# Rescheduling the prologue loads and the per-patch interleaving of table copies, expert products and patch finishing in a fused deformable-conv and mixture-of-experts kernel

A Trainium2 kernel in raw Bass, reviewed for correctness before it was run.

## The reference

~~~python
import numpy as np
import jax
import jax.numpy as jnp
def _softmax(x, axis=-1):
    return jax.nn.softmax(x, axis=axis)
def _gelu(x):
    return jax.nn.gelu(x, approximate=True)
def _silu(x):
    return jax.nn.silu(x)
def _sigmoid(x):
    return jax.nn.sigmoid(x)
def _layernorm(x, axis=-1, eps=1e-5):
    m = jnp.mean(x, axis=axis, keepdims=True)
    v = jnp.var(x, axis=axis, keepdims=True)
    return (x - m) / jnp.sqrt(v + eps)
def _scatter_add(tgt, idx, src, axis=0):
    return tgt.at[idx].add(src)
def _segment_sum(src, seg, n):
    return jax.ops.segment_sum(src, seg, n)
kernel_name = 'mk_conv_preact_d2_conv_nchw256_d92bb9'
def setup_inputs(seed: int = 0):
    np.random.seed(seed)
    _w = jnp.asarray
    def _rec_inputs():
        import jax
        import jax.numpy as jnp
        _gk = jax.random.key(seed)
        x = -0.0002144 + 1 * jax.random.normal(jax.random.fold_in(_gk, 1), (4, 256, 80, 80), jnp.float32)
        return x
    x = _rec_inputs()
    def _L0_conv_setup():
        import jax, jax.numpy as jnp
        import numpy as np
        from jax import lax
        K = 3
        def _offset_conv(x, w_off):
            return lax.conv_general_dilated(x, w_off, window_strides=(1, 1), padding=((1, 1), (1, 1)), dimension_numbers=('NCHW', 'OIHW', 'NCHW'))
        def _deform_conv(x, offsets, w_deform):
            B, C, H, W = x.shape
            KK = K * K
            off = offsets.reshape(B, KK, 2, H, W)
            dy, dx = (off[:, :, 0], off[:, :, 1])
            kgy = (jnp.arange(K) - 1).repeat(K).astype(x.dtype)
            kgx = jnp.tile(jnp.arange(K) - 1, K).astype(x.dtype)
            base_y = jnp.arange(H, dtype=x.dtype)[:, None]
            base_x = jnp.arange(W, dtype=x.dtype)[None, :]
            py = base_y[None, None] + kgy[None, :, None, None] + dy
            px = base_x[None, None] + kgx[None, :, None, None] + dx
            y0 = jnp.floor(py)
            x0 = jnp.floor(px)
            wy1 = py - y0
            wy0 = 1.0 - wy1
            wx1 = px - x0
            wx0 = 1.0 - wx1
            def gather(yf, xf):
                valid = (yf >= 0) & (yf <= H - 1) & (xf >= 0) & (xf <= W - 1)
                yi = jnp.clip(yf, 0, H - 1).astype(jnp.int32)
                xi = jnp.clip(xf, 0, W - 1).astype(jnp.int32)
                v = jax.vmap(lambda xb, yb, xb2: xb[:, yb, xb2])(x, yi, xi)
                return v * valid[:, None].astype(x.dtype)
            val = (wy0 * wx0)[:, None] * gather(y0, x0) + (wy0 * wx1)[:, None] * gather(y0, x0 + 1) + (wy1 * wx0)[:, None] * gather(y0 + 1, x0) + (wy1 * wx1)[:, None] * gather(y0 + 1, x0 + 1)
            Cout = w_deform.shape[0]
            wk = w_deform.reshape(Cout, C, KK)
            return jnp.einsum('bckhw,ock->bohw', val, wk)
        key = jax.random.key(seed)
        k1, k2, k3 = jax.random.split(key, 3)
        B, C, H, W = (4, 256, 80, 80)
        Cout = 256
        x = jax.random.normal(k1, (B, C, H, W), dtype=jnp.float32)
        w_off = jax.random.normal(k2, (2 * K * K, C, K, K), dtype=jnp.float32) * 0.01
        w_deform = jax.random.normal(k3, (Cout, C, K, K), dtype=jnp.float32) * 0.05
        return {'x': x, 'w_off': w_off, 'w_deform': w_deform}
    _L0_conv_all = _L0_conv_setup()
    _L0_conv_in = {k: v for k, v in _L0_conv_all.items() if k in ('w_off', 'w_deform', )}
    del _L0_conv_all
    def _L1_conv_setup():
        import jax, jax.numpy as jnp
        import numpy as np
        B, C1, C2, H, W = (8, 256, 256, 80, 80)
        E, S = (4, 1)
        key = jax.random.key(seed)
        k1, k2, k3, k4 = jax.random.split(key, 4)
        x = jax.random.normal(k1, (B, C1, H, W), dtype=jnp.float32)
        Wr = jax.random.normal(k2, (C1, E), dtype=jnp.float32) * 0.02
        We = jax.random.normal(k3, (E, C1, C2), dtype=jnp.float32) * 0.02
        Ws = jax.random.normal(k4, (S, C1, C2), dtype=jnp.float32) * 0.02
        return {'x': x, 'Wr': Wr, 'We': We, 'Ws': Ws, 'top_k': 1}
    _L1_conv_all = _L1_conv_setup()
    _L1_conv_in = {k: v for k, v in _L1_conv_all.items() if k in ('Wr', 'We', 'Ws', )}
    del _L1_conv_all
    return {
        "x": x,
        "L0_conv_w_off": _L0_conv_in["w_off"],
        "L0_conv_w_deform": _L0_conv_in["w_deform"],
        "L1_conv_Wr": _L1_conv_in["Wr"],
        "L1_conv_We": _L1_conv_in["We"],
        "L1_conv_Ws": _L1_conv_in["Ws"],
    }
def reference(x, L0_conv_w_off, L0_conv_w_deform, L1_conv_Wr, L1_conv_We, L1_conv_Ws):
    import jax
    import jax.numpy as jnp
    def _L0_conv_ref(x, w_off, w_deform):
        import jax, jax.numpy as jnp
        import numpy as np
        from jax import lax
        K = 3
        def _offset_conv(x, w_off):
            return lax.conv_general_dilated(x, w_off, window_strides=(1, 1), padding=((1, 1), (1, 1)), dimension_numbers=('NCHW', 'OIHW', 'NCHW'))
        def _deform_conv(x, offsets, w_deform):
            B, C, H, W = x.shape
            KK = K * K
            off = offsets.reshape(B, KK, 2, H, W)
            dy, dx = (off[:, :, 0], off[:, :, 1])
            kgy = (jnp.arange(K) - 1).repeat(K).astype(x.dtype)
            kgx = jnp.tile(jnp.arange(K) - 1, K).astype(x.dtype)
            base_y = jnp.arange(H, dtype=x.dtype)[:, None]
            base_x = jnp.arange(W, dtype=x.dtype)[None, :]
            py = base_y[None, None] + kgy[None, :, None, None] + dy
            px = base_x[None, None] + kgx[None, :, None, None] + dx
            y0 = jnp.floor(py)
            x0 = jnp.floor(px)
            wy1 = py - y0
            wy0 = 1.0 - wy1
            wx1 = px - x0
            wx0 = 1.0 - wx1
            def gather(yf, xf):
                valid = (yf >= 0) & (yf <= H - 1) & (xf >= 0) & (xf <= W - 1)
                yi = jnp.clip(yf, 0, H - 1).astype(jnp.int32)
                xi = jnp.clip(xf, 0, W - 1).astype(jnp.int32)
                v = jax.vmap(lambda xb, yb, xb2: xb[:, yb, xb2])(x, yi, xi)
                return v * valid[:, None].astype(x.dtype)
            val = (wy0 * wx0)[:, None] * gather(y0, x0) + (wy0 * wx1)[:, None] * gather(y0, x0 + 1) + (wy1 * wx0)[:, None] * gather(y0 + 1, x0) + (wy1 * wx1)[:, None] * gather(y0 + 1, x0 + 1)
            Cout = w_deform.shape[0]
            wk = w_deform.reshape(Cout, C, KK)
            return jnp.einsum('bckhw,ock->bohw', val, wk)
        offsets = _offset_conv(x, w_off)
        return _deform_conv(x, offsets, w_deform)
    def _L1_conv_ref(x, Wr, We, Ws, top_k):
        import jax, jax.numpy as jnp
        import numpy as np
        B, C1, C2, H, W = (8, 256, 256, 80, 80)
        E, S = (4, 1)
        b, c, h, w = x.shape
        n = b * h * w
        t = x.transpose(0, 2, 3, 1).reshape(n, c)
        probs = jax.nn.softmax(t @ Wr, axis=-1)
        vals, idx = jax.lax.top_k(probs, top_k)
        wts = vals / jnp.sum(vals, axis=-1, keepdims=True)
        gate = jnp.zeros_like(probs).at[jnp.arange(n)[:, None], idx].set(wts)
        y = jnp.einsum('nc,ecd->end', t, We)
        routed = jnp.einsum('ne,end->nd', gate, y)
        shared = jnp.einsum('nc,scd->nd', t, Ws) / Ws.shape[0]
        out = (routed + shared).reshape(b, h, w, -1).transpose(0, 3, 1, 2)
        return out
    def _gn(v, G=32, eps=1e-5):
        B_, C_, H_, W_ = v.shape
        g = v.reshape(B_, G, C_ // G, H_, W_)
        m = jnp.mean(g, axis=(2, 3, 4), keepdims=True)
        s = jnp.var(g, axis=(2, 3, 4), keepdims=True)
        return ((g - m) / jnp.sqrt(s + eps)).reshape(v.shape)
    def _ln_c(v, eps=1e-6):
        m = jnp.mean(v, axis=1, keepdims=True)
        s = jnp.var(v, axis=1, keepdims=True)
        return (v - m) / jnp.sqrt(s + eps)
    def _ln_t(v, eps=1e-5):
        m = jnp.mean(v, axis=-1, keepdims=True)
        s = jnp.var(v, axis=-1, keepdims=True)
        return (v - m) / jnp.sqrt(s + eps)
    def _to_tokens(v):
        B_, C_, H_, W_ = v.shape
        return v.reshape(B_, C_, H_ * W_).transpose(0, 2, 1)
    def _from_tokens(t, like):
        B_, C_, H_, W_ = like.shape
        return t.transpose(0, 2, 1).reshape(B_, C_, H_, W_)
    x = x + _L0_conv_ref(_gn(x), L0_conv_w_off, L0_conv_w_deform)
    x = x + _L1_conv_ref(_gn(x), L1_conv_Wr, L1_conv_We, L1_conv_Ws, 1)
    return x
_drawn_inputs = setup_inputs
def setup_inputs(seed=0):
    import zlib
    import numpy as np
    out = dict(_drawn_inputs(seed))
    spreads = {}
    factors = {}
    for name, (base, spread) in spreads.items():
        noise = np.random.default_rng([zlib.crc32(name.encode()), seed]).standard_normal(out[name].shape)
        drawn = base * np.exp(spread * noise) if base else spread * noise
        out[name] = jnp.asarray(drawn.astype(out[name].dtype))
    for name, factor in factors.items():
        out[name] = (out[name] * factor).astype(out[name].dtype)
    return out
~~~

## The kernel before

This version passed the check below.

Parts that the change does not touch are left out, as marked.

~~~python
from contextlib import ExitStack
import concourse.bass as bass
from concourse import mybir
F32 = mybir.dt.float32
BF16 = mybir.dt.bfloat16
I32 = mybir.dt.int32
U32 = mybir.dt.uint32
ALU = mybir.AluOpType
ACT = mybir.ActivationFunctionType
AX = mybir.AxisListType
P = 128
IMAGES, CH, SIDE = 4, 256, 80
HALVES = CH // P
TAPS = 9
PATCH = 16
STRIPS = SIDE // PATCH
COLS = SIDE // PATCH
TILES = 2
PIX = PATCH * PATCH
STRIP_PIX = PATCH * SIDE
STRIP_TILES = COLS * TILES
EXPERTS = 4
OFFS = 2 * TAPS
GROUP = 8
RIM = 2
WIDE = SIDE + 2 * RIM
ENTRIES = (SIDE + 2 * RIM - 1) * WIDE
TROW = 112
TURNS = WIDE * PATCH // TROW
CHUNK = 2
CHUNKS = TURNS // CHUNK
PAIRS = COLS * TAPS
UNITS = PAIRS * TILES
RING = 9
STRIP_RING = STRIPS + 1
QUADS = 4
PART_ROUNDS = -(-TAPS * HALVES // QUADS)
CHUNK_SLOTS = 6
PART_SLOTS = PART_ROUNDS + 2
STAT_PIX = 320
STAT_PIECES = SIDE * SIDE // STAT_PIX
PREP = 15
STAGE = 3 * HALVES
EPS = 1e-5
SETS = 3
START = 1
# ... lines 47 to 55 left out
STEPS = [Step(b) for b in range(-2, IMAGES + 1)]
# ... lines 57 to 75 left out
GN_A, GN_B, GN_C = 4, 4, 3
GN_OPS = GN_A + GN_B + GN_C
def build(nc, x, w_offset, w_deform, w_router, w_expert, w_shared, ident, group_mean, position,
          strip_row, first_wins, sum_parts, out):
    chain_of = gn_chains()
    tables = [nc.dram_tensor(f"table{b}", [ENTRIES, 2 * CH], F32, kind="Internal") for b in range(IMAGES)]
    with ExitStack() as ctx:
        def sb(name, shape, dt=F32):
            return ctx.enter_context(nc.sbuf_tensor(name, shape, dt))
        def pb(name, shape):
            return ctx.enter_context(nc.psum_tensor(name, shape, F32))
        def sem(name):
            return ctx.enter_context(nc.semaphore(name))
# ... lines 89 to 179 left out
        ROUTE = 5
        ZEROED = 7
        CONSTS = 8
        started = {
            "sync": [(table_out[0], 16), (table_out[1], 16), (out_stored, 16)],
            "scalar": [(val_ready, 1), (part_copied, 1), (table_copied, 1)],
            "tensor": [(conv_done, 1), (mask_done, 1), (moe_done, 1)],
            "vector": [(x1_done, 1), (xm_ready, 1), (out_ready, 1), (prepped, 1)],
        }
# ... lines 189 to 191 left out
        def reuse(n, l):
            return n if isinstance(l, int) and l == 0 else n - 1
        spare = corners[:, :, :].rearrange("p u (b h n) -> p (u b) h n", b=2, h=HALVES)
        def expert_buffers(final, j):
# ... lines 196 to 198 left out
            return (spare[:, EXPERTS * n, :, :], [spare[:, EXPERTS * n + e, :, :] for e in range(1, EXPERTS)],
                    [p_turn[0], p_turn[1], p_table_bank][n][:, P:512], [p_moe, p_acc[0], p_acc[1]][n])
        strip_odd = x1[:, STRIP_RING - 2:STRIP_RING, :, :, :].rearrange("p q h r c -> p (q h r c)")[
            :, 0:HALVES * (PATCH + 2) * WIDE].rearrange("p (h r c) -> p h r c", h=HALVES, c=WIDE)
        strip_bufs = [strip, strip_odd]
        part_bufs = [part[:, :], val[:, 0, 0, :]]
        table_banks = [p_table, p_moe[:, :].rearrange("p (i c) -> p i c", i=CHUNK)]
        part_banks = [p_part, p_acc[0]]
        offs_banks = [p_turn[n][:, 0:STRIP_TILES * OFFS] for n in range(2)]
        def by_expert_mask(bank):
            return bank.bitcast(BF16).rearrange("p (e n) -> p e n", e=EXPERTS - 1)
        block = ctx.enter_context(nc.Block())
        @block.sync
        def _(sp):
            start(sp, "sync")
            sp.dma_start(idn[:, :], ident).then_inc(consts_in, 16)
            sp.dma_start(gmean[:, :], group_mean).then_inc(consts_in, 16)
            sp.dma_start(posc[:, :, :], position).then_inc(consts_in, 16)
            sp.dma_start(srow[:, :], strip_row).then_inc(consts_in, 16)
            sp.dma_start(order[:, :, :], first_wins).then_inc(consts_in, 16)
            sp.dma_start(wrt[:, :, :], w_router).then_inc(consts_in, 16)
            sp.dma_start(pick[:, :], sum_parts).then_inc(consts_in, 16)
            sp.wait_ge(zeroed, ZEROED)
            sp.dma_start(woff[:, :, 0:OFFS], w_offset).then_inc(consts_in, 16)
            def load_x(image, i):
                sp.dma_start(xin[:, :, 1 + PATCH * i:1 + PATCH * (i + 1), :].rearrange("p h r c -> p h (r c)"),
                             x[image, :, :, STRIP_PIX * i:STRIP_PIX * (i + 1)].rearrange("h p n -> p h n")
                             ).then_inc(x_in[i], 16)
            def rims():
                zeros = strip[0:WIDE, 0, :, :].rearrange("p r c -> p (r c)")
                for t in tables:
                    last = ENTRIES - WIDE
                    sp.dma_start(t[0:WIDE, :], zeros[:, 0:2 * CH]).then_inc(rim_out, 16)
                    sp.dma_start(t[WIDE:2 * WIDE, 0:CH], zeros[:, 0:CH]).then_inc(rim_out, 16)
                    sp.dma_start(t[last - WIDE:last, CH:2 * CH], zeros[:, 0:CH]).then_inc(rim_out, 16)
                    sp.dma_start(t[last:ENTRIES, :], zeros[:, 0:2 * CH]).then_inc(rim_out, 16)
            def strip_body(step, s, last):
                if step.sample is not None:
                    q = STRIPS * step.sample + s
                    if step.expert is not None:
                        sp.wait_ge(out_stored, 16 * START + (q - STRIPS) * 16)
                    sp.dma_start(x1[:, bass.ds(q % STRIP_RING, 1), :, :, :].rearrange("p o h r c -> p (o h) (r c)"),
                                 x[step.sample, :, :, bass.ds(STRIP_PIX * s, STRIP_PIX)].rearrange("h p n -> p h n")
                                 ).then_inc(resid_in, 16)
                if step.only_table:
                    if s > 0:
                        sp.wait_ge(staged, STAGE * (s + 1))
                        for i in range(s - 1, STRIPS if last else s):
                            load_x(step.refill, i)
                elif last and step.refill is not None:
                    if step.table is not None:
                        sp.wait_ge(staged, STAGE * STRIPS * (step.table + 1))
                    for i in range(STRIPS):
                        if step.sample is not None:
                            sp.wait_ge(conv_done, START + PAIRS * (STRIPS * step.sample + s) + 2 * i + 1)
                        load_x(step.refill, i)
                if step.table is not None:
                    t = tables[step.table]
                    for c in range(CHUNKS):
                        sp.wait_ge(table_copied, START + CHUNKS * (STRIPS * step.table + s) + c + 1)
                        f = (PATCH * s + RIM) * WIDE + TROW * CHUNK * c
                        src = turned[:, c % 2, :, :]
                        sp.dma_start(t[bass.ds(f, TROW * CHUNK), 0:CH].rearrange("(i p) c -> p i c", p=TROW),
                                     src).then_inc(table_out[c % 2], 16)
                        sp.dma_start(t[bass.ds(f - WIDE, TROW * CHUNK), CH:2 * CH].rearrange("(i p) c -> p i c", p=TROW),
                                     src).then_inc(table_out[c % 2], 16)
                if step.expert is not None:
                    q = STRIPS * step.expert + s
                    sp.wait_ge(out_ready, START + COLS * (q + 1))
                    sp.dma_start(out[step.expert, :, :, bass.ds(STRIP_PIX * s, STRIP_PIX)].rearrange("h p n -> p h n"),
                                 x1[:, bass.ds(q % STRIP_RING, 1), :, :, :].rearrange("p o h r c -> p (o h) (r c)")
                                 ).then_inc(out_stored, 16)
            for i, step in enumerate(STEPS):
                each_strip(sp, step, lambda s, first, last: strip_body(step, s, last))
                if step.only_refill:
                    rims()
# ... lines 275 to 279 left out
        def _(pool):
            nc.gpsimd.memset(strip[:, :, :, :], 0.0).then_inc(zeroed, 1)
            nc.gpsimd.memset(xin[:, :, 0:1, :], 0.0).then_inc(zeroed, 1)
            nc.gpsimd.memset(xin[:, :, SIDE + 1:SIDE + 2, :], 0.0).then_inc(zeroed, 1)
            nc.gpsimd.memset(shift_below[:, :, :], 0.0).then_inc(zeroed, 1)
            nc.gpsimd.memset(zero[:, :], 0.0).then_inc(zeroed, 1)
# ... lines 286 to 307 left out
            for step in STEPS:
                if step.sample is not None:
                    pool.wait_ge(prepped, START + PREP * STRIPS * (step.sample + 1))
                    pool.wait_ge(rim_out, 16 * 4 * IMAGES)
                    for half in range(2):
                        pool.wait_ge(table_out[half], 16 * START + 16 * CHUNKS * STRIPS * (step.sample + 1))
                    each_strip(pool, step, lambda s, first, last: strip_body(step, s, last))
        @block.scalar
        def _(act):
            start(act, "scalar")
            act.wait_ge(zeroed, ZEROED)
            def scale_corner(q, l):
                j, k = divmod(l % PAIRS, TAPS)
                for t in range(TILES):
                    local = TILES * (l % PAIRS) + t
                    act.wait_ge(gathered[local % RING], 16 * (UNITS // RING * (q + l // PAIRS) + local // RING + 1))
                    c = corners[:, local % RING, 0:CH]
                    nc.scalar.activation(c, c, ACT.Identity, bias=zero[:, 0:1],
                                         scale=weight[j][:, t, k, 0:1]).then_inc(scaled, 1)
            def copy_val(q, l):
                n = PAIRS * q + l
                act.wait_ge(unit_free, RING + TILES * (n + 1))
                act.wait_ge(conv_done, START + reuse(n, l % PAIRS))
                b = l % PAIRS % 2
                nc.scalar.activation(val[:, b, :, :].rearrange("p h n -> p (h n)"), p_turn[b][:, :],
                                     ACT.Copy).then_inc(val_ready, 1)
            def stage(s, piece, edge_row, strip=strip):
# ... lines 335 to 337 left out
                if piece == 0:
                    nc.scalar.activation(strip[:, h, 1:1 + PATCH, cols], xin[:, h, bass.ds(PATCH * s + 1, PATCH), :],
                                         ACT.Identity, bias=shift_x[:, h:h + 1], scale=sc).then_inc(staged, 1)
                elif piece == 1:
                    bias = zero[:, 0:1] if edge_row else shift_x[:, h:h + 1]
                    nc.scalar.activation(strip[:, h, 0:1, cols], xin[:, h, bass.ds(PATCH * s, 1), :],
                                         ACT.Identity, bias=bias, scale=sc).then_inc(staged, 1)
                else:
                    nc.scalar.activation(strip[:, h, 1 + PATCH:2 + PATCH, cols],
                                         xin[:, h, bass.ds(PATCH * (s + 1) + 1, 1), :], ACT.Identity,
                                         bias=shift_below[:, bass.ds(s, 1), h], scale=sc).then_inc(staged, 1)
            def normalize_patch(q, j, final):
                g = COLS * q + j
# ... lines 351 to 359 left out
                for h in range(HALVES):
# ... lines 361 to 365 left out
                    ).then_inc(xn_ready, 1)
            def copy_part(g, bank, to):
                act.wait_ge(part_done, g + 1)
                nc.scalar.activation(to, bank[:, 0:PIX], ACT.Copy).then_inc(part_copied, 1)
            def copy_chunk(q, c, bank):
                act.wait_ge(table_turned, CHUNKS * q + c + 1)
                act.wait_ge(table_out[c % 2], 16 * START + 16 * 2 * (CHUNKS // 2 * q + c // 2))
                nc.scalar.activation(turned[:, c % 2, :, :], bank[0:TROW, :, :], ACT.Copy).then_inc(table_copied, 1)
            def first_table_body(i, step, s, last):
                for j in range(COLS):
                    g = COLS * s + j
                    copy_part(g, part_banks[g % 2], part_bufs[g % 2])
                    copy_chunk(s, j, table_banks[j % 2])
                    if not last:
                        if j == 0:
                            act.wait_ge(part_done, COLS * s)
                            act.wait_ge(table_turned, CHUNKS * s)
                        for piece in [(0,), (1, 2), (3,), (4, 5), ()][j]:
                            stage(s + 1, piece, False, strip_bufs[(s + 1) % 2])
                copy_chunk(s, CHUNKS - 1, table_banks[(CHUNKS - 1) % 2])
                if last:
                    gn_take_root(chain_of[i, "x"])
                    act.wait_ge(gn_dve, GN_OPS * (chain_of[i, "x"] + 1))
                    act.wait_ge(offs_done, STRIPS * (step.table + 1))
                    for piece in range(STAGE):
                        stage(0, piece, True)
            def gn_take_root(chain):
                act.wait_ge(gn_dve, GN_OPS * chain + GN_A + GN_B)
                nc.scalar.activation(root[:, :], gvar[:, :], ACT.Sqrt).then_inc(gn_root, 1)
            def final_body(step, s, last):
                for j in range(COLS - 2 if last else COLS):
                    normalize_patch(STRIPS * step.expert + s, j + 2, True)
            def strip_body(i, step, s, last):
                if step.only_expert:
                    final_body(step, s, last)
                    return
                if step.only_table:
                    first_table_body(i, step, s, last)
                    return
                for j in range(COLS):
                    for k in range(TAPS):
                        l = TAPS * j + k
                        if step.sample is not None:
                            q = STRIPS * step.sample + s
                            if not (last and l + 1 >= PAIRS):
                                copy_val(q, l + 1)
                            if not (last and l + 3 >= PAIRS):
                                scale_corner(q, l + 3)
                        if step.table is not None and l < CHUNK_SLOTS * CHUNKS and l % CHUNK_SLOTS == 1:
                            copy_chunk(STRIPS * step.table + s, l // CHUNK_SLOTS, p_table)
                        if step.table is not None and l < PART_SLOTS * COLS and l % PART_SLOTS == PART_ROUNDS:
                            copy_part(COLS * (STRIPS * step.table + s) + l // PART_SLOTS, p_part, part[:, :])
                        if step.expert is not None and k == 6 and not (last and j == COLS - 1):
                            normalize_patch(STRIPS * step.expert + s, j + 1, False)
                        if j == COLS - 1:
                            if last and step.refill is not None:
                                if k == 5:
                                    gn_take_root(chain_of[i, "x"])
                                if k == 8:
                                    act.wait_ge(gn_dve, GN_OPS * (chain_of[i, "x"] + 1))
                                    if step.table is not None:
                                        act.wait_ge(offs_done, STRIPS * (step.table + 1))
                                    else:
                                        act.wait_ge(rim_out, 16 * 4 * IMAGES)
                                    for piece in range(STAGE):
                                        stage(0, piece, True)
                            elif not last and step.table is not None and 2 <= k < 2 + STAGE:
                                act.wait_ge(offs_done, STRIPS * step.table + s + 1)
                                stage(s + 1, k - 2, False)
            for i, step in enumerate(STEPS):
                if step.sample is not None:
# ... lines 437 to 440 left out
                    copy_val(STRIPS * step.sample, 0)
                if step.expert is not None:
                    act.wait_ge(gn_dve, GN_OPS * (chain_of[i - 1, "x1"] + 1))
                    for j in range(2 if step.only_expert else 1):
                        normalize_patch(STRIPS * step.expert, j, step.only_expert)
                each_strip(act, step, lambda s, first, last: strip_body(i, step, s, last))
                if step.sample is not None:
                    if step.sample + 1 < IMAGES:
# ... lines 449 to 452 left out
        def _(pe):
            start(pe, "tensor")
            pe.wait_ge(consts_in, 16 * CONSTS)
            def turn_pair(q, l):
                n = PAIRS * q + l
# ... lines 458 to 466 left out
            def conv_pair(q, l):
# ... lines 468 to 472 left out
                for m in range(HALVES):
                    for h in range(HALVES):
                        mm = nc.tensor.matmul(p_acc[j % 2][:, PIX * m:PIX * (m + 1)],
                                              wdef[:, HALVES * k + h, P * m:P * (m + 1)], val[:, l % 2, h, :],
                                              start=(k == 0 and h == 0 and m == 0), stop=(k == TAPS - 1),
                                              skip_group_check=True)
                mm.then_inc(conv_done, 1)
            def part_round(j, i, strip, bank):
                for kh in range(QUADS * i, min(QUADS * (i + 1), TAPS * HALVES)):
# ... lines 482 to 514 left out
            def table_turn(q, c):
                pe.wait_ge(table_copied, START + CHUNKS * q + c)
                turn_chunk(c, strip, p_table)
            def first_table_body(i, step, s, last):
                pe.wait_ge(staged, STAGE * (s + 1))
                for j in range(COLS + 1):
                    g = COLS * s + j
# ... lines 522 to 526 left out
                    if j < CHUNKS:
                        if CHUNKS * s + j >= 2:
                            pe.wait_ge(table_copied, START + CHUNKS * s + j - 1)
                        turn_chunk(j, strip_bufs[s % 2], table_banks[j % 2])
                    if j > 0:
# ... lines 532 to 550 left out
            def spread_masks(g, j, final):
                masks = by_expert_mask(expert_buffers(final, j % COLS)[2])
                pe.wait_ge(routed, ROUTE * (g + 1))
                for e in range(1, EXPERTS):
                    for t in range(TILES):
                        mm = nc.tensor.transpose(masks[:, e - 1, P * t:P * (t + 1)],
                                                 mask[:, t, e:e + 1].to_broadcast([P, P]), idn_bf[:, :])
                mm.then_inc(mask_done, 1)
            def expert_products(g, j, e, final):
                every, own, _, bank = expert_buffers(final, j)
                if e == 0:
                    pe.wait_ge(xn_ready, HALVES * (g + 1))
                    pe.wait_ge(out_ready, START + (g - 1 if final else g))
                else:
                    pe.wait_ge(xm_ready, START + (EXPERTS - 1) * g + e)
                for m in range(HALVES):
                    for h in range(HALVES):
                        pixels = own[e - 1][:, h, :] if e else every[:, h, :]
                        mm = nc.tensor.matmul(bank[:, PIX * m:PIX * (m + 1)],
                                              wexp[:, HALVES * e + h, P * m:P * (m + 1)], pixels,
                                              start=(e == 0 and h == 0 and m == 0), stop=(e == EXPERTS - 1),
                                              skip_group_check=True)
                mm.then_inc(moe_done, 1)
            def expert_part(q, j, k, last):
                g = COLS * q + j
                if k == 0:
                    expert_products(g, j, 0, False)
                if k == 1:
                    spread_masks(g, j, False)
                if k == 3:
                    expert_products(g, j, 1, False)
                if k == 5:
                    expert_products(g, j, 2, False)
                if k == 7:
                    if not (last and j == COLS - 1):
                        logits(g + 1, j + 1, False)
                    expert_products(g, j, 3, False)
            def final_body(step, s, last):
                for j in range(COLS):
                    g = COLS * (STRIPS * step.expert + s) + j
                    ahead = not (last and j == COLS - 1)
                    if ahead:
                        logits(g + 1, j + 1, True)
# ... lines 594 to 599 left out
            def strip_body(i, step, s, last):
                if step.only_expert:
                    final_body(step, s, last)
                    return
                if step.only_table:
                    first_table_body(i, step, s, last)
                    return
                if step.table is not None:
                    q = STRIPS * step.table + s
                    pe.wait_ge(staged, STAGE * (q + 1))
                    pe.wait_ge(prepped, START + PREP * q)
                for j in range(COLS):
                    for k in range(TAPS):
                        l = TAPS * j + k
                        if step.sample is not None:
                            q = STRIPS * step.sample + s
                            if not (last and l + 1 >= PAIRS):
                                turn_pair(q, l + 1)
                            conv_pair(q, l)
                        if step.table is not None and j < COLS - 1:
                            q = STRIPS * step.table + s
                            if l % CHUNK_SLOTS == 0:
                                table_turn(q, l // CHUNK_SLOTS)
                            if l < PART_SLOTS * COLS:
                                offset_part(q, l)
                        if step.expert is not None:
                            expert_part(STRIPS * step.expert + s, j, k, last)
                        if last and step.refill is not None and l == TAPS * (COLS - 1) + 4:
                            done = 0 if step.table is None else CHUNKS * STRIPS * (step.table + 1)
                            gn_group_sums(chain_of[i, "x"], done)
            for i, step in enumerate(STEPS):
                if step.sample is not None:
                    if step.sample == 0:
                        pe.wait_ge(weights_in, 16 * 3)
                        pe.wait_ge(consts_made, 3)
                    turn_pair(STRIPS * step.sample, 0)
                if step.expert is not None:
                    logits(COLS * STRIPS * step.expert, 0, step.only_expert)
                if step.only_expert:
                    spread_masks(COLS * STRIPS * step.expert, 0, True)
                each_strip(pe, step, lambda s, first, last: strip_body(i, step, s, last))
                if step.sample is not None:
                    tables_done = CHUNKS * STRIPS * min(step.sample + 2, IMAGES)
                    gn_group_sums(chain_of[i, "x1"], tables_done)
        @block.vector
        def _(dve):
            start(dve, "vector")
            dve.wait_ge(consts_in, 16 * CONSTS)
            nc.vector.tensor_copy(idn_bf[:, :], idn[:, :]).then_inc(consts_made, 1)
            def blend(q, l):
                n = PAIRS * q + l
                l = l % PAIRS
                j, k = divmod(l, TAPS)
                for c in range(1, 4):
                    for t in range(TILES):
                        unit = (TILES * l + t) % RING
                        if c == 1:
                            dve.wait_ge(scaled, TILES * n + t + 1)
                        else:
                            dve.wait_ge(blended, 6 * n + 2 * (c - 2) + t + 1)
                        acc = corners[:, unit, 0:CH]
                        nc.vector.scalar_tensor_tensor(
                            out=acc, in0=corners[:, unit, CH * c:CH * (c + 1)], scalar=weight[j][:, t, k, c:c + 1],
                            in1=acc, op0=ALU.mult, op1=ALU.add).then_inc(blended, 1)
            def finish_patch(q, s, j):
                g = COLS * q + j
                dve.wait_ge(conv_done, START + TAPS * (g + 1))
                if j == 0:
                    dve.wait_ge(resid_in, 16 * (q + 1))
                at = x1[:, bass.ds(q % STRIP_RING, 1), :, :, PATCH * j:PATCH * (j + 1)].rearrange(
                    "p o h r c -> p (o h) r c")
                nc.vector.tensor_tensor(at, p_acc[j % 2][:, :].rearrange("p (h r c) -> p h r c", h=HALVES, c=PATCH),
                                        at, ALU.add).then_inc(x1_done, 1)
                dve.wait_ge(x1_done, START + g + 1)
                for h in range(HALVES):
                    nc.vector.bn_stats(stat_x1[:, h, bass.ds(COLS * s + j, 1), :],
                                       x1[:, bass.ds(q % STRIP_RING, 1), h, :, PATCH * j:PATCH * (j + 1)]
                                       .rearrange("p o r c -> p (o r) c")).then_inc(x1_stats, 1)
            def prepare(q, s, op, offs=p_offs):
# ... lines 679 to 715 left out
                ins.then_inc(prepped, 1)
            def route(g):
                logits = p_logits.rearrange("p (t e) -> p t e", e=EXPERTS)
                best = top[:, :].rearrange("p (t o) -> p t o", o=1).to_broadcast([P, TILES, EXPERTS])
# ... lines 720 to 730 left out
            def mask_pixels(g, j, e, final):
# ... lines 732 to 737 left out
                nc.vector.tensor_tensor(own[e - 1], every[:, :, :],
                                        by_expert_mask(masks)[:, e - 1:e, :].to_broadcast([P, HALVES, PIX]),
                                        ALU.mult).then_inc(xm_ready, 1)
            def finish_output(q, j, final):
                g = COLS * q + j
                products = expert_buffers(final, j)[3]
# ... lines 744 to 746 left out
                nc.vector.tensor_tensor(at, products[:, :].rearrange("p (h r c) -> p h r c", h=HALVES, c=PATCH),
                                        at, ALU.add).then_inc(out_ready, 1)
            def x_stat(image, n):
                i, rest = divmod(n, HALVES * STRIP_PIX // STAT_PIX)
                h, c = divmod(rest, STRIP_PIX // STAT_PIX)
                dve.wait_ge(x_in[i], 16 * (image + 1))
                rows = STAT_PIX // SIDE
                at = 1 + PATCH * i + rows * c
                nc.vector.bn_stats(stat_x[:, h, STRIP_PIX // STAT_PIX * i + c, :],
                                   xin[:, h, at:at + rows, :].rearrange("p r c -> p (r c)")).then_inc(x_stats, 1)
            def gn_before(chain, stats):
                base = GN_OPS * chain
# ... lines 759 to 764 left out
            def gn_middle(chain):
                base = GN_OPS * chain + GN_A
                dve.wait_ge(gn_sums, chain + 1)
                nc.vector.tensor_copy(gmv[:, :, :].rearrange("p h v -> p (h v)"), p_table[:, 0, 0:2 * HALVES]).then_inc(gn_dve, 1)
                dve.wait_ge(gn_dve, base + 1)
                nc.vector.tensor_tensor(gsq[:, :], gmv[:, :, 0], gmv[:, :, 0], ALU.mult).then_inc(gn_dve, 1)
# ... lines 771 to 796 left out
            def first_table_body(i, step, s, last):
# ... lines 798 to 801 left out
                if last:
                    dve.wait_ge(x_stats, HALVES * STAT_PIECES * (step.refill + 1))
                    gn_before(chain_of[i, "x"], stat_x)
                dve.wait_ge(prepped, START + PREP * s)
# ... lines 806 to 810 left out
            def strip_body(i, step, s, first, last):
                if step.only_expert:
                    final_body(step, s, last)
                    return
# ... lines 815 to 817 left out
                for j in range(COLS):
                    for k in range(TAPS):
                        l = TAPS * j + k
                        if step.sample is not None and l == 0 and not first:
                            finish_patch(STRIPS * step.sample + s - 1, s - 1, COLS - 1)
                        if step.sample is not None and not (last and l + 2 >= PAIRS):
                            blend(STRIPS * step.sample + s, l + 2)
                        if step.table is not None and j == COLS - 1:
                            ops = 4 if last else 2
                            for op in range(ops * k, min(ops * (k + 1), PREP)):
                                prepare(STRIPS * step.table + s, s, op)
                        if step.expert is not None:
                            q = STRIPS * step.expert + s
                            if k == 2 or k == 3 or k == 5:
                                mask_pixels(COLS * q + j, j, (k + 1) // 2, False)
                            if k == 8:
                                if not (last and j == COLS - 1):
                                    route(COLS * q + j + 1)
                                finish_output(q, j, False)
                        if last and step.refill is not None:
                            if TAPS + 2 <= l < TAPS + 2 + 20:
                                for n in range(2 * (l - TAPS - 2), 2 * (l - TAPS - 2) + 2):
                                    x_stat(step.refill, n)
                            if l == TAPS * (COLS - 1) + 3:
                                dve.wait_ge(x_stats, HALVES * STAT_PIECES * (step.refill + 1))
                                gn_before(chain_of[i, "x"], stat_x)
                            if l == TAPS * (COLS - 1) + 5:
                                gn_middle(chain_of[i, "x"])
                            if l == TAPS * (COLS - 1) + 7:
                                gn_after(chain_of[i, "x"], scale_x, shift_x, True)
                        if step.sample is not None and k == 0 and j:
                            finish_patch(STRIPS * step.sample + s, s, j - 1)
            for i, step in enumerate(STEPS):
                if step.sample == 0:
                    blend(0, 0)
                    blend(0, 1)
                if step.expert is not None:
                    route(COLS * STRIPS * step.expert)
                if step.only_expert:
                    for e in range(1, EXPERTS):
                        mask_pixels(COLS * STRIPS * step.expert, 0, e, True)
                each_strip(dve, step, lambda s, first, last: strip_body(i, step, s, first, last))
                if step.only_refill:
                    dve.wait_ge(weights_in, 16 * 3)
                    by_expert = wexp[:, :, :].rearrange("p (e h) n -> p e (h n)", e=EXPERTS)
                    nc.vector.tensor_tensor(by_expert[:, 1:EXPERTS, :], by_expert[:, 1:EXPERTS, :],
                                            by_expert[:, 0:1, :].to_broadcast([P, EXPERTS - 1, HALVES * CH]),
                                            ALU.subtract).then_inc(consts_made, 1)
                    dve.wait_ge(consts_made, 2)
                    nc.vector.tensor_tensor(wexp[:, 0:HALVES, :].rearrange("p h n -> p (h n)"),
                                            wexp[:, 0:HALVES, :].rearrange("p h n -> p (h n)"),
                                            xm[:, 0, :, :].rearrange("p h n -> p (h n)"), ALU.add).then_inc(consts_made, 1)
                if step.sample is not None:
                    finish_patch(STRIPS * step.sample + STRIPS - 1, STRIPS - 1, COLS - 1)
                    dve.wait_ge(x1_stats, HALVES * COLS * STRIPS * (step.sample + 1))
                    more = step.sample + 1 < IMAGES
                    gn_before(chain_of[i, "x1"], stat_x1)
                    if more:
                        blend(STRIPS * (step.sample + 1), 0)
                    gn_middle(chain_of[i, "x1"])
                    if more:
                        blend(STRIPS * (step.sample + 1), 1)
                    gn_after(chain_of[i, "x1"], scale_x1, shift_x1, False)
def kernel(x, L0_conv_w_off, L0_conv_w_deform, L1_conv_Wr, L1_conv_We, L1_conv_Ws):
    import numpy as np
# ... lines 883 to 886 left out
    tap = np.arange(TAPS)[None, None, :]
    py = (tile % TILES) * 8 + p[:, None, None] // PATCH + tap // 3 - 1
    px = (tile // TILES) * PATCH + p[:, None, None] % PATCH + tap % 3 - 1
    position = np.stack([np.broadcast_to(a, (P, STRIP_TILES, TAPS)) for a in (py, px)], 1)
    position = position.reshape(P, 2, STRIP_TILES * TAPS).astype(np.float32)
    strip_row = np.broadcast_to(np.arange(STRIPS) * PATCH, (P, STRIPS)).astype(np.float32)
    ident = np.eye(P, dtype=np.float32)
    group_mean = np.kron(np.eye(P // GROUP), np.full((GROUP, GROUP), 1 / GROUP)).astype(np.float32)
    sum_parts = np.tile(np.eye(P // QUADS, OFFS), (QUADS, 1)).astype(np.float32)
# ... lines 896 to 911 left out
    args = [nc.dram_tensor(f"{name}_dram", a.shape, mybir.dt.from_np(a.dtype), kind="ExternalInput").ap()
            for name, a in arrays.items()]
    out = nc.dram_tensor("out_dram", (IMAGES, HALVES, P, SIDE * SIDE), F32, kind="ExternalOutput").ap()
# ... lines 915 to 918 left out
~~~

## The change

The change shortens the start-up and removes stalls in the steady loop. The first strip of image 0 is loaded ahead of the constants, and VectorE no longer waits for constants before taking statistics. ScalarE evacuates the table and offset banks before its sampling work in each slot. The last addition for an expert patch moves from slot 8 to slot 0 of the next patch, with the first expert product and the convolution's patch finish moved one slot later to match.

~~~diff
--- before.py
+++ after.py
@@ -210,21 +210,24 @@
         block = ctx.enter_context(nc.Block())
         @block.sync
         def _(sp):
             start(sp, "sync")
+            def load_x(image, i):
+                sp.dma_start(xin[:, :, 1 + PATCH * i:1 + PATCH * (i + 1), :].rearrange("p h r c -> p h (r c)"),
+                             x[image, :, :, STRIP_PIX * i:STRIP_PIX * (i + 1)].rearrange("h p n -> p h n")
+                             ).then_inc(x_in[i], 16)
+            load_x(0, 0)
             sp.dma_start(idn[:, :], ident).then_inc(consts_in, 16)
             sp.dma_start(gmean[:, :], group_mean).then_inc(consts_in, 16)
             sp.dma_start(posc[:, :, :], position).then_inc(consts_in, 16)
             sp.dma_start(srow[:, :], strip_row).then_inc(consts_in, 16)
             sp.dma_start(order[:, :, :], first_wins).then_inc(consts_in, 16)
             sp.dma_start(wrt[:, :, :], w_router).then_inc(consts_in, 16)
             sp.dma_start(pick[:, :], sum_parts).then_inc(consts_in, 16)
+            for i in range(1, STRIPS):
+                load_x(0, i)
             sp.wait_ge(zeroed, ZEROED)
             sp.dma_start(woff[:, :, 0:OFFS], w_offset).then_inc(consts_in, 16)
-            def load_x(image, i):
-                sp.dma_start(xin[:, :, 1 + PATCH * i:1 + PATCH * (i + 1), :].rearrange("p h r c -> p h (r c)"),
-                             x[image, :, :, STRIP_PIX * i:STRIP_PIX * (i + 1)].rearrange("h p n -> p h n")
-                             ).then_inc(x_in[i], 16)
             def rims():
                 zeros = strip[0:WIDE, 0, :, :].rearrange("p r c -> p (r c)")
                 for t in tables:
                     last = ENTRIES - WIDE
@@ -244,14 +247,12 @@
                     if s > 0:
                         sp.wait_ge(staged, STAGE * (s + 1))
                         for i in range(s - 1, STRIPS if last else s):
                             load_x(step.refill, i)
-                elif last and step.refill is not None:
-                    if step.table is not None:
-                        sp.wait_ge(staged, STAGE * STRIPS * (step.table + 1))
+                elif last and step.sample is not None and step.refill is not None:
+                    sp.wait_ge(staged, STAGE * STRIPS * (step.table + 1))
                     for i in range(STRIPS):
-                        if step.sample is not None:
-                            sp.wait_ge(conv_done, START + PAIRS * (STRIPS * step.sample + s) + 2 * i + 1)
+                        sp.wait_ge(conv_done, START + PAIRS * (STRIPS * step.sample + s) + 2 * i + 1)
                         load_x(step.refill, i)
                 if step.table is not None:
                     t = tables[step.table]
                     for c in range(CHUNKS):
@@ -404,18 +405,18 @@
                     return
                 for j in range(COLS):
                     for k in range(TAPS):
                         l = TAPS * j + k
+                        if step.table is not None and l < CHUNK_SLOTS * CHUNKS and l % CHUNK_SLOTS == 1:
+                            copy_chunk(STRIPS * step.table + s, l // CHUNK_SLOTS, p_table)
+                        if step.table is not None and l < PART_SLOTS * COLS and l % PART_SLOTS == PART_ROUNDS:
+                            copy_part(COLS * (STRIPS * step.table + s) + l // PART_SLOTS, p_part, part[:, :])
                         if step.sample is not None:
                             q = STRIPS * step.sample + s
                             if not (last and l + 1 >= PAIRS):
                                 copy_val(q, l + 1)
                             if not (last and l + 3 >= PAIRS):
                                 scale_corner(q, l + 3)
-                        if step.table is not None and l < CHUNK_SLOTS * CHUNKS and l % CHUNK_SLOTS == 1:
-                            copy_chunk(STRIPS * step.table + s, l // CHUNK_SLOTS, p_table)
-                        if step.table is not None and l < PART_SLOTS * COLS and l % PART_SLOTS == PART_ROUNDS:
-                            copy_part(COLS * (STRIPS * step.table + s) + l // PART_SLOTS, p_part, part[:, :])
                         if step.expert is not None and k == 6 and not (last and j == COLS - 1):
                             normalize_patch(STRIPS * step.expert + s, j + 1, False)
                         if j == COLS - 1:
                             if last and step.refill is not None:
@@ -572,11 +573,10 @@
                                               skip_group_check=True)
                 mm.then_inc(moe_done, 1)
             def expert_part(q, j, k, last):
                 g = COLS * q + j
-                if k == 0:
+                if k == 1:
                     expert_products(g, j, 0, False)
-                if k == 1:
                     spread_masks(g, j, False)
                 if k == 3:
                     expert_products(g, j, 1, False)
                 if k == 5:
@@ -643,10 +643,8 @@
                     gn_group_sums(chain_of[i, "x1"], tables_done)
         @block.vector
         def _(dve):
             start(dve, "vector")
-            dve.wait_ge(consts_in, 16 * CONSTS)
-            nc.vector.tensor_copy(idn_bf[:, :], idn[:, :]).then_inc(consts_made, 1)
             def blend(q, l):
                 n = PAIRS * q + l
                 l = l % PAIRS
                 j, k = divmod(l, TAPS)
@@ -829,12 +827,14 @@
                         if step.expert is not None:
                             q = STRIPS * step.expert + s
                             if k == 2 or k == 3 or k == 5:
                                 mask_pixels(COLS * q + j, j, (k + 1) // 2, False)
-                            if k == 8:
-                                if not (last and j == COLS - 1):
-                                    route(COLS * q + j + 1)
-                                finish_output(q, j, False)
+                            if k == 8 and not (last and j == COLS - 1):
+                                route(COLS * q + j + 1)
+                            if k == 0 and j:
+                                finish_output(q, j - 1, False)
+                            elif k == 0 and not first:
+                                finish_output(q - 1, COLS - 1, False)
                         if last and step.refill is not None:
                             if TAPS + 2 <= l < TAPS + 2 + 20:
                                 for n in range(2 * (l - TAPS - 2), 2 * (l - TAPS - 2) + 2):
                                     x_stat(step.refill, n)
@@ -844,9 +844,9 @@
                             if l == TAPS * (COLS - 1) + 5:
                                 gn_middle(chain_of[i, "x"])
                             if l == TAPS * (COLS - 1) + 7:
                                 gn_after(chain_of[i, "x"], scale_x, shift_x, True)
-                        if step.sample is not None and k == 0 and j:
+                        if step.sample is not None and k == 1 and j:
                             finish_patch(STRIPS * step.sample + s, s, j - 1)
             for i, step in enumerate(STEPS):
                 if step.sample == 0:
                     blend(0, 0)
@@ -856,9 +856,13 @@
                 if step.only_expert:
                     for e in range(1, EXPERTS):
                         mask_pixels(COLS * STRIPS * step.expert, 0, e, True)
                 each_strip(dve, step, lambda s, first, last: strip_body(i, step, s, first, last))
+                if step.expert is not None and not step.only_expert:
+                    finish_output(STRIPS * step.expert + STRIPS - 1, COLS - 1, False)
                 if step.only_refill:
+                    dve.wait_ge(consts_in, 16 * CONSTS)
+                    nc.vector.tensor_copy(idn_bf[:, :], idn[:, :]).then_inc(consts_made, 1)
                     dve.wait_ge(weights_in, 16 * 3)
                     by_expert = wexp[:, :, :].rearrange("p (e h) n -> p e (h n)", e=EXPERTS)
                     nc.vector.tensor_tensor(by_expert[:, 1:EXPERTS, :], by_expert[:, 1:EXPERTS, :],
                                             by_expert[:, 0:1, :].to_broadcast([P, EXPERTS - 1, HALVES * CH]),
~~~

## The check

The check is the build for the chip, then a run in the instruction-level simulator with its race detector on. The run must end, and the outputs must be finite and agree with the reference within bounds. The ways it can end:

A. it passes
B. a data race: two accesses to the same memory (SBUF, PSUM or DRAM) that nothing orders, a PSUM bank conflict among them
C. a semaphore race: a wait that different increments can meet, or an increment or clear that is not ordered with a wait and can change what the wait sees
D. deadlock or hang: instructions wait on each other for ever, whether the build finds the cycle, the simulator stops, or the run times out
E. NaN or inf turns up in an output or on the way
F. wrong values: finite, but they differ from the reference by more than the check allows
G. a read of memory that was never written or still holds another tile's data, or an access out of bounds
H. the build refuses the kernel: no space, an operand or instruction that the hardware rules do not allow, or a check of the builder such as low-precision accumulation
I. the chip stops the program with an error

## The review, before the run

Steps run from b = -2 to 4. Steps 1 to 3 have both a sample and an expert, and step 4 is expert only. A strip has 45 slots, l = 9j + k.

**`p_moe`, `out_ready`.** This place deserves the least trust. `finish_output(g-1)` now runs on VectorE at k = 0 of patch g. TensorE restarts `p_moe` at k = 1, behind `pe.wait_ge(out_ready, START + (g - 1 if final else g))`, so patches 0..g-1 have been read before `start` overwrites the bank. As the Trainium skill's PSUM page states, engines must be ordered per bank, and this wait does that.
- Cycle check: VectorE at l = 9j blends pair l+2 before `finish_output`. Its scaling was done by ScalarE at l-1. It then needs `moe_done` from TensorE slot 7 of the previous patch. Neither depends on TensorE's k = 1.
- Count: j = 0..3 finish inside the strip. j = 4 finishes at l = 0 of the next strip (`elif k == 0 and not first`) or in the call after `each_strip`. That is five per strip and 25 per image.
- Final step: the first final patch is g = 75, and its wait covers only patches up to 73, while patch 74 used `p_moe`. The trailing `finish_output` stands before `gn_before`, so `gn_dve`, then normalization, then `xn_ready` order it.

**Masked pixel buffers.** Mask writes start at k = 2. `finish_output(g-1)` and its wait for the previous products still come first in VectorE order. `routed` still guards `spread_masks`.

**Output store and the ring of six.** Sync ends strip s with `wait_ge(out_ready, START + COLS * (q + 1))`, which is now met at VectorE l = 0 of strip s+1.
- The residual load into that slot waits on `out_stored`, and its data is first needed at l = 10.
- ScalarE chunk 2 (l = 13) needs sync's chunk 0 of the same strip. Sync gets there after VectorE l = 0 and, in the last strip, after `conv_done` + 9 (TensorE l = 8). No loop results.

**ScalarE order.** `copy_chunk` at l = 6c+1 needs TensorE's turn at 6c, which needs `val_ready` for 6c (ScalarE 6c-1) and blend 6c+1 (ScalarE 6c-2). `copy_part` at l = 5, 12, 19, 26, 33 needs rounds ending one slot earlier. Neither needs the `copy_val` or `scale_corner` that now follow it.

**`finish_patch` at k = 1.** Two accumulators alternate. Patch j+1 starts at 9j+9, and patch j-1 is finished at 9j+1. The odd wrap (j = 4 to j = 0, both `p_acc[0]`) is still served by the untouched l == 0 call and the call after the step. The `x1_stats` total is unchanged.

**Early x load.** `load_x(0, i)` writes rows 1..80. The Pool memsets cover rows 0 and 81, so the bytes are disjoint. Each `x_in[i]` is still incremented once for image 0. The narrowed `elif` covers steps 0 and 1, where `step.table` exists.

**Late `consts_in` wait on VectorE.** The old wait also implied `zeroed`, because `woff` is loaded after it.
- `gn_after` apparently writes `shift_below`, which Pool clears. The order survives: `zeroed`, `woff`, `consts_in`, TensorE, `gn_sums`, VectorE. There is a second path through ScalarE and `gn_root`.
- `x_stat` reads only `xin` rows guarded by `x_in`.
- `posc`, `srow` and `order` are used in later steps, after the wait.

**`idn_bf`.** It is now written after the first normalization. TensorE waits `consts_made, 3` before sample 0, and the visible use is in `spread_masks`. The strip is copied uncast by sync into an F32 table, so table turns should use the F32 identity. The increments are still 1, 2, 3. The part of `turn_chunk` not shown is the remaining doubt.

**Others.** No shapes, dtypes or arithmetic change, so numerics are safe. `(q - 1) % STRIP_RING` has the same form as the expression already passed to `finish_patch`, so the build should accept it. No new buffers are taken.

Chances: A 87%, B 4%, C 1%, D 4%, E 0.5%, F 1%, G 1%, H 1%, I 0.5%.

Forecast: A

## The result

The version passed the check.

## Which parts matter

Each of these was run through the same check:

- the change without its part at lines 221 to 253 (from `sp.wait_ge(zeroed, ZEROED)`) of the kernel before: failed with a data race ("RaceCondition: Single-core race (core 0) / WRITE(xin) without proper synchronization with prior op READ(xin) which is DVE instruction #1, but this WRITE is only synchronized with DVE instructions through #0. The current op is SDMA packets on HWDGE queue of SP (qSPDynamicHW) engines 0,1,2,3,4,5,6,7,8,9,10,11,12,13,14,15 (#9 on engine 0). / Prior Instruction I-25780 : DVE BNStats wait:S[x_in0]>=16 out=[dt.float32@stat_x_set:[[240, 128], [1, 6]]] in=[dt.float32@xin_set+80:[[13120, 128], [1, 320]]]  update:S[x_stats]++1")
- the change without its part at lines 647 to 836 (from `dve.wait_ge(consts_in, 16 * CONSTS)`) of the kernel before: failed with a data race ("RaceCondition: Single-core race (core 0) / WRITE(wexp) without proper synchronization with prior op READ(wexp) which is DVE instruction #54, but this WRITE is only synchronized with DVE instructions through #53. / Prior Instruction I-25884 : DVE TensorTensor wait:S[weights_in]>=48 out=[dt.float32@wexp_set+512:[[2048, 128], [1, 1536]]] in=[dt.float32@wexp_set+512:[[2048, 128], [1, 1536]], dt.float32@wexp_set:[[2048, 128], [0, 3], [1, 512]]] op=AluOpType.subtract  update:S[consts_made]++1")

## Why

The version passed. Two runs with a part left out show two places where the change could not be taken piecemeal. The rest is by reading.

**One load of image 0.** The new code issues `load_x(0, 0)` first and strips 1 to 4 before the `zeroed` wait. The old branch `elif last and step.refill is not None:` also fired in step -2, which has no sample and no table, and there it loaded image 0 with no wait in the branch. The new condition `step.sample is not None and step.refill is not None` excludes that step.

With the part at lines 221 to 253 left out, the early `load_x(0, 0)` stays and the old branch loads strip 0 again. The detector reported a write of `xin` against a read by "DVE BNStats wait:S[x_in0]>=16". That read is released by the first load, and nothing orders the second load after it. A second increment of `x_in[0]` would also satisfy the image 1 wait, `16 * (image + 1)` = 32, too early; no run shows this.

The next refill of `xin` keeps its order. In the table-only step it waits on `staged`. Staging follows `gn_dve`, which follows the `x_stats` wait before `gn_before`.

**One copy into `idn_bf`.** `consts_made` must count the copy, the subtraction and the addition as 1, 2, 3. `dve.wait_ge(consts_made, 2)` then means that the subtraction is done before the addition overwrites `wexp[:, 0:HALVES, :]`, which the subtraction reads.

With the part at lines 647 to 836 left out, the early copy stays beside the new one. The two copies supply the 2, so the wait no longer covers the subtraction. The message names "AluOpType.subtract" as "DVE instruction #54", with ordering only "through #53". A count fits if numbering starts at one and the lines left out add no VectorE work: one early copy, 40 `x_stat` calls, 11 `GN_OPS` and the second copy make 53, and the subtraction is 54.

**Statistics before constants.** Dropping the wait at the head of VectorE is safe for `x_stat`. It waits on `x_in[i]` itself and reads rows 1 to 80, while Pool clears rows 0 and 81.

**`p_moe`.** TensorE opens patch g behind `pe.wait_ge(out_ready, START + (g - 1 if final else g))`. Outside the last step this covers patches 0 to g-1, so the bank is read before `start` overwrites it. The wait came with the old code and needed no change.

The later `finish_output` still runs 25 times an image: four in each strip, and the fifth at slot 0 of the next strip or after `each_strip`. Without the call after `each_strip` an image would give 24, and sync's last wait `START + COLS * (q + 1)` would be short (not run). That call stands before `gn_before`. The last step's first product is therefore ordered through `gn_dve` and `xn_ready`, although its own `out_ready` wait reaches only patch 73.

**Not settled.** No run isolates the ScalarE reordering, the move of `expert_products` to slot 1, or `finish_patch` at slot 1. The run without lines 647 to 836 also put `finish_output` back at slot 8, but it stopped at the `wexp` race, so it says nothing about that move. By reading, leaving the first product at slot 0 looks like a stall rather than a fault (not run). The waits at the head of `conv_pair` and `turn_pair` are among the lines left out.

## On a chip

No chip run is shown, so both correctness on silicon and any time gained are open. The Trainium skill's PSUM page says that hardware does not arbitrate two engines on one bank and quadrant but raises an error. On a chip the moved reads of `p_moe` and `p_acc` therefore rest on the semaphore ordering in the code, such as `out_ready`, `moe_done`, `conv_done` and `x1_done`, and in the last step `gn_dve` and `xn_ready`; some of these waits are among the lines left out.

## The review in hindsight

The forecast was right. Two short counts in it match the runs with a part left out. "Each `x_in[i]` is still incremented once for image 0. The narrowed `elif` covers steps 0 and 1" is the condition whose loss gave the `xin` race. "The increments are still 1, 2, 3" is the condition whose loss gave the `wexp` race.

The review put its least trust in `p_moe` and worked that out with real patch numbers, including the gap at patch 74 that the final wait does not cover. The passing run agrees with that part, but no shown run isolates it.

One thin spot is that the review stated both counts without naming the `xin` or the `wexp` overwrite that each prevents. The wait for 2 on `consts_made` is the only wait in the code shown that orders the addition into `wexp` after the subtraction. The single load is what keeps `xin` stable under `x_stat`.

## What to carry to other kernels

When a load or a constant's set-up moves earlier or later, check that its old site is gone in every step of the schedule. A duplicate can overwrite a buffer that its reader was already released to read, as the `xin` run shows. Recount every wait on the semaphore that the moved instruction increments: one extra increment can let a wait pass before the instruction it stands for, even on the same engine, as the `wexp` run shows.
